# A change to a kernel

A Trainium2 kernel in raw Bass. Each change is traced through the code before it is run; then its result is given, and at the end why.

## The inputs

The reference program's inputs, by name, type and shape:

~~~text
L0_attn_hidden: float32 [8, 512, 128]
L0_attn_Wq: float32 [128, 128]
L0_attn_Wk: float32 [128, 128]
L0_attn_Wv: float32 [128, 128]
L0_attn_conv_q: float32 [128, 4]
L0_attn_conv_k: float32 [128, 4]
L0_attn_conv_v: float32 [128, 4]
L0_attn_Wb: float32 [16, 128]
L0_attn_Wa: float32 [16, 128]
L0_attn_A_log: float32 [16]
L0_attn_dt_bias: float32 [16]
L0_attn_Wg: float32 [128, 128]
L0_attn_norm_w: float32 [8]
L0_attn_Wo: float32 [128, 128]
L0_ffn_w_router: float32 [128, 8]
L0_ffn_w_up: float32 [7, 128, 512]
L0_ffn_w_gate: float32 [7, 128, 512]
L0_ffn_w_down: float32 [7, 512, 128]
L0_ffn_ws_up: float32 [128, 512]
L0_ffn_ws_gate: float32 [128, 512]
L0_ffn_ws_down: float32 [512, 128]
L1_attn_Wq: float32 [128, 128]
L1_attn_bq: float32 [128]
L1_attn_Wk: float32 [128, 128]
L1_attn_bk: float32 [128]
L1_attn_Wv: float32 [128, 128]
L1_attn_bv: float32 [128]
L1_attn_Wo: float32 [128, 128]
L1_attn_bo: float32 [128]
L1_attn_nrope_freq: float32 [1]
L1_ffn_W_r: float32 [128, 128]
L1_ffn_W_k: float32 [128, 128]
L1_ffn_W_v: float32 [128, 128]
L1_ffn_mu_r: float32 [128]
L1_ffn_mu_k: float32 [128]
~~~

## The kernel

This version passes the check below. Parts that the changes do not touch are left out, as marked.

~~~python
from contextlib import ExitStack
import numpy as np
import concourse.bass as bass
from concourse import mybir
F32 = mybir.dt.float32
I32 = mybir.dt.int32
ALU = mybir.AluOpType
ACT = mybir.ActivationFunctionType
AX_X = mybir.AxisListType.X
P = 128
BANK = 512
class Core:
    def __init__(self, nc, ctx):
        self.nc, self.ctx, self.sems = nc, ctx, []
    def sb(self, name, shape, dt=F32, ctx=None):
        return (ctx or self.ctx).enter_context(self.nc.sbuf_tensor(name, shape, dt))
    def sem(self, name):
        self.sems.append(self.nc.alloc_semaphore(name))
        return self.sems[-1]
    def end_layer_part(self):
        self.nc.clear_and_free_semaphores(self.sems)
        self.nc.all_engine_barrier()
        self.sems = []
def bc(ap, axis, n):
    shape = list(ap.shape)
    shape.insert(axis, n)
    return ap.unsqueeze(axis).to_broadcast(shape)
def delta_in(core, g, din):
    nc, B, T = core.nc, g.B, g.T
    TB = T // P
# ... lines 31 to 37 stand in the diff
        sb = lambda n, s, dt=F32: core.sb(n, s, dt, ctx)
        w_rows = sb("A_w_rows", [P, 5, P])
        wba_rows = sb("A_wba_rows", [P, P])
        conv = sb("A_conv", [P, 3, KC])
        taps = sb("A_taps", [P, KC, P])
        wT = sb("A_wT", [P, 4 + KC, P])
        wbaT = sb("A_wbaT", [P, P])
        stats = sb("A_stats", [P, g.NT, 6])
        mv = sb("A_mv", [P, g.NT, 2])
        rstd = sb("A_rstd", [P, g.NT])
# ... lines 48 to 70 stand in the diff
                def load_x(b):
                    sp.dma_start(x[:, b * TB:(b + 1) * TB, :],
                                 x_rows_dram[:, b * TB:(b + 1) * TB, :]).then_inc(s_x[b], 16)
                load_x(0)
                for i, n in enumerate(("Wq", "Wk", "Wv", "Wg", "Wo")):
                    sp.dma_start(w_rows[:, i, :], din["L0_attn_" + n]).then_inc(s_w, 16)
                sp.wait_ge(s_zero, 1)
                sp.dma_start(wba_rows[0:g.NH, :], din["L0_attn_Wb"]).then_inc(s_w, 16)
                sp.dma_start(wba_rows[g.NH:NB2, :], din["L0_attn_Wa"]).then_inc(s_w, 16)
                for i, n in enumerate("qkv"):
                    sp.dma_start(conv[:, i, :], din["L0_attn_conv_" + n]).then_inc(s_w, 16)
                for b in range(1, B):
                    load_x(b)
                for dst, n, times in ((g.norm_w, "norm_w", g.NH), (g.A_log, "A_log", B), (g.dt_bias, "dt_bias", B)):
                    sp.dma_start(dst[:, :], bc(din["L0_attn_" + n], 0, times)).then_inc(s_small, 16)
                for b in range(B):
                    rows = slice(b * g.NH, (b + 1) * g.NH)
# ... lines 88 to 100 stand in the diff
            def _(pool):
                nc.gpsimd.memset(wba_rows[:, :], 0.0).then_inc(s_zero, 1)
                nc.gpsimd.memset(g.ident[:, :], 0.0).then_inc(s_pad, 1)
                pool.wait_ge(s_pad, 1)
                nc.gpsimd.affine_select(out=g.ident[:, :], in_=g.ident[:, :], compare_op=ALU.not_equal,
                                        fill=1.0, base=0, pattern=[[-1, P]],
                                        channel_multiplier=1).then_inc(s_id, 1)
                nc.gpsimd.memset(xnT[:, :, 0:KC - 1], 0.0).then_inc(s_pad, 1)
                for t in range(0, g.NT, 2):
                    if t % (g.NT // 2) == 0:
                        pool.wait_ge(s_rstd, t // (g.NT // 2) + 1)
                    nc.gpsimd.tensor_scalar(xn[:, t, :], x[:, t, :], mv[:, t, 0:1], rstd[:, t:t + 1],
                                            ALU.subtract, ALU.mult).then_inc(s_xnp, 1)
            @block.vector
            def _(dve):
                v = nc.vector
                def statistics(h):
                    for t in range(h * g.NT // 2, (h + 1) * g.NT // 2):
                        if t % TB == 0:
                            dve.wait_ge(s_x[t // TB], 16)
                        v.bn_stats(stats[:, t, :], x[:, t, :]).then_inc(s_st, 1)
                        if t % TB > 0:
                            dve.wait_ge(s_st, t)
                            v.bn_aggr(mv[:, t - 1, :], stats[:, t - 1, :]).then_inc(s_mv, 1)
                        if t % TB == TB - 1:
                            dve.wait_ge(s_st, t + 1)
                            v.bn_aggr(mv[:, t, :], stats[:, t, :]).then_inc(s_mv, 1)
                def normalize(h):
                    sl = slice(h * g.NT // 2, (h + 1) * g.NT // 2)
                    dve.wait_ge(s_std, h + 1)
                    v.reciprocal(rstd[:, sl], rstd[:, sl]).then_inc(s_rstd, 1)
                    dve.wait_ge(s_rstd, h + 1)
                    for t in range(sl.start + 1, sl.stop, 2):
                        v.tensor_scalar(xn[:, t, :], x[:, t, :], mv[:, t, 0:1], rstd[:, t:t + 1],
                                        ALU.subtract, ALU.mult).then_inc(s_xnv, 1)
                statistics(0)
                dve.wait_ge(s_w, 16 * 10)
                for j in range(KC):
                    v.tensor_scalar(taps[:, j, :], w_rows[:, 2, :], conv[:, 2, j:j + 1], None, ALU.mult).then_inc(s_tap, 1)
                normalize(0)
                statistics(1)
                dve.wait_ge(s_wtr, 1)
                v.tensor_copy(wT[:, 0:4, :], bank(2)).then_inc(s_wev, 1)
                dve.wait_ge(s_wtr, 2)
                v.tensor_copy(wT[:, 4:, :], bank(3)).then_inc(s_wev, 1)
                dve.wait_ge(s_wtr, 3)
                v.tensor_copy(g.woT[:, :], bank(4)[:, 0:P]).then_inc(s_wev, 1)
                v.tensor_copy(wbaT[:, :], bank(4)[:, P:2 * P]).then_inc(s_wev, 1)
                normalize(1)
                for b in range(B):
                    outputs = range(2 if folded(b) else 3)
                    for step in range(1, KC):
                        j = KC - 1 - step
                        for i in outputs:
                            c = convs_before(b) + i
                            if step == 1:
# ... lines 157 to 165 stand in the diff
                def std(h):
                    sl = slice(h * g.NT // 2, (h + 1) * g.NT // 2)
# ... lines 168 to 216 stand in the diff
                pe.wait_ge(s_id, 1)
                pe.wait_ge(s_w, 16 * 10)
                for i in range(4):
                    tr = nc.tensor.transpose(bank(2)[:, i * P:(i + 1) * P], w_rows[:, i, :], g.ident[:, :])
                tr.then_inc(s_wtr, 1)
                pe.wait_ge(s_tap, KC)
                for j in range(KC):
                    tr = nc.tensor.transpose(bank(3)[:, j * P:(j + 1) * P], taps[:, j, :], g.ident[:, :])
# ... lines 225 to 260 stand in the diff
    def __call__(self, ins):
        ins.then_inc(self.sem, 1)
        self.n += 1
        self.eng.wait_ge(self.sem, self.n)
def delta_rule(core, g):
    nc, T, D = core.nc, g.T, g.D
    bank = g.bank
    C = 4
    N = T // C
    NB = 16
    M = N // NB
    TC = NB * C
    RP = NB // 2
    SR = 3 * NB
    NP = C * C
    W_OF = [C - d for d in range(C)]
    PREP = 6 + 2 * C
    STEPS = PREP + 2 * C
    PLACE_AT = [PREP // 2 + 2 + i for i in range(C)]
    qk_at = [NB * sum(W_OF[:d]) for d in range(C)]
    kk_at = [None] + [NB * (sum(W_OF) + sum(W_OF[1:d])) for d in range(1, C)]
    with ExitStack() as ctx:
        sb = lambda n, s, dt=F32: core.sb(n, s, dt, ctx)
        kd = sb("B_kd", [P, 2, D, NB, C])
        W = sb("B_W", [P, 2, NB, C, D])
        U = sb("B_U", [P, 2, NB, C, D])
        V = sb("B_V", [P, 2, NB, C, D])
        S = sb("B_S", [P, SR, D, D])
        QK = sb("B_QK", [P, M, NB * NP])
        T2 = sb("B_T2", [P, NB, C - 2])
        T3 = sb("B_T3", [P, 3, NB])
        TW, TU = sb("B_TW", [P, NB, C, C]), sb("B_TU", [P, NB, C, C])
        P1 = sb("B_P1", [P, 2 * RP, C, D, D + 1])
        P2 = sb("B_P2", [P, 2, D * D, C + 1])
        PQ = sb("B_PQ", [P, D, NB * NP])
        XP = sb("B_XP", [P, C * (C + 1) // 2, 2 * D, NB])
        OT = sb("B_OT", [P, 2, D + C, C, NB, D])
        Gam = sb("B_Gam", [P, N])
        kdc, qgc, nbg = sb("B_kdc", [P, N, C]), sb("B_qgc", [P, N, C]), sb("B_nbg", [P, N, C])
        rq, rk = sb("B_rq", [P, T]), sb("B_rk", [P, T])
        ms = rq
        early = OT[:, :, :, :, :, :].rearrange("p a x i n v -> p (a x i n v)")
        E = early[:, 0:C * T].rearrange("p (e t) -> p e t", e=C)
        G = early[:, C * T:2 * C * T].rearrange("p (e t) -> p e t", e=C)
        a_ex, a_s, a_s2, a_p = (early[:, (2 * C + i) * T:(2 * C + i + 1) * T] for i in range(4))
        sqq = early[:, 0:D * T].rearrange("p (d t) -> p d t", d=D)
        sqk = P1[:, :, :, :, :].rearrange("p n i v x -> p (n i v x)")[:, 0:D * T].rearrange("p (d t) -> p d t", d=D)
        zabs = a_p
        cfs = early[:, (2 * C + 4) * T - T:(2 * C + 4) * T]
        (s_dve, s_sq, s_ss, s_z, s_ee, s_ea, s_G, s_E, s_rt, s_sig, s_cf) = (core.sem("B_" + n) for n in (
            "dve", "squares", "norms", "z", "exp_z", "exp_A", "G", "E", "roots", "beta", "coefficients"))
        (s_p1, s_r1, s_p2, s_r2, s_dec, s_ur) = (core.sem("B_" + n) for n in (
            "P1", "R1", "P2", "R2", "decayed", "u_in_ring"))
        (s_pq, s_pqs, s_qk, s_kd, s_prep, s_xp, s_xs, s_w, s_u) = (core.sem("B_" + n) for n in (
            "pq", "pq_summed", "qk", "kd", "prep", "x_products", "x_summed", "w_placed", "u_placed"))
        (s_qg, s_op, s_os, s_oe, s_osq, s_ms, s_rms, s_o, s_pool) = (core.sem("B_" + n) for n in (
            "qg", "o_products", "o_summed", "o_placed", "o_squared", "ms", "rms", "o", "pool"))
        blocks = lambda ap: ap.rearrange("p d (n c) -> p d n c", c=C)
        q4, k4, v4, E4, G4 = (blocks(a) for a in (g.q[:, :, :], g.k, g.v[:, :, :], E, G))
        b3, rq3, rk3 = (a[:, :].rearrange("p (n c) -> p n c", c=C) for a in (g.beta, rq, rk))
        osq = g.q[:, :, :]
        def pairs(ap, at, w):
            return ap[:, at:at + NB * w].rearrange("p (n i) -> p n i", i=w)
        def chunk_pairs(ap, at, w):
            return ap[:, :, at:at + NB * w].rearrange("p m (n i) -> p m n i", i=w)
        with nc.Block() as block:
            @block.tensor
            def _(pe):
                for i in range(2):
                    for d in range(D):
                        if d == 0:
                            pe.wait_ge(s_sq, 2 * i + 1)
                        if d == D // 2:
                            pe.wait_ge(s_sq, 2 * i + 2)
                        mm = nc.tensor.matmul(bank(6 + i), g.ident[:, :], (sqq, sqk)[i][:, d, :],
                                              start=(d == 0), stop=(d == D - 1))
                    mm.then_inc(s_ss, 1)
                def sum_pairs(m):
                    pe.wait_ge(s_pq, m + 1)
                    if m >= 2:
                        pe.wait_ge(s_qk, m - 1)
                    for d in range(D):
                        mm = nc.tensor.matmul(bank(m % 2)[:, 0:NB * NP], g.ident[:, :], PQ[:, d, :],
                                              start=(d == 0), stop=(d == D - 1))
                    mm.then_inc(s_pqs, 1)
                def sum_x(m, i):
# ... lines 347 to 351 left out
                    for j in range(i + 1):
                        mm = nc.tensor.matmul(bank(2 + n % 2)[:, 0:2 * D * NB], g.ident[:, :],
                                              XP[:, i * (i + 1) // 2 + j, :, :].rearrange("p x n -> p (x n)"),
                                              start=(j == 0), stop=(j == i))
                    mm.then_inc(s_xs, 1)
                def sum_o(m):
# ... lines 358 to 360 left out
                    for x in range(D + C):
                        i0 = max(x - D, 0)
                        mm = nc.tensor.matmul(bank(4 + m % 2)[:, i0 * NB * D:], g.ident[:, :],
                                              OT[:, m % 2, x, i0:, :, :].rearrange("p i n v -> p (i n v)"),
                                              start=(x == 0), stop=(x == D + C - 1))
                    mm.then_inc(s_os, 1)
# ... lines 367 to 434 left out
            def _(act):
# ... lines 436 to 451 left out
                def place_x(m, i):
# ... lines 453 to 458 left out
                    nc.scalar.copy(W[:, m % 2, :, i, :], src[:, :, 0:D]).then_inc(s_w, 1)
                    nc.scalar.copy(U[:, m % 2, :, i, :], src[:, :, D:]).then_inc(s_u, 1)
                def u_to_ring(h):
# ... lines 462 to 466 left out
                    nc.scalar.copy(P1[:, n0:n0 + RP, :, :, D].rearrange("p n i v -> p (n i v)"),
                                   U[:, m % 2, n0:n0 + RP, :, :].rearrange("p n i v -> p (n i v)")).then_inc(s_ur, 1)
                def decay(n):
                    act.wait_ge(s_r2, n + 1)
                    nc.scalar.activation(P2[:, n % 2, :, C], S[:, n % SR, :, :].rearrange("p k v -> p (k v)"),
                                         ACT.Copy, scale=Gam[:, n:n + 1]).then_inc(s_dec, 1)
                def place_o(m):
# ... lines 474 to 476 left out
                    for i in range(C):
                        nc.scalar.copy(blocks(g.o[:, :, :])[:, :, m * NB:(m + 1) * NB, i],
# ... lines 479 to 502 left out
            def _(dve):
# ... lines 504 to 556 left out
                v.nop().then_inc(s_cf, 1)
                def wait_prep(m, step):
                    dve.wait_ge(s_prep, m * PREP + min(step, PREP))
                def prep(m, step):
# ... lines 561 to 563 left out
                    if step > 0:
                        wait_prep(m, step)
                    if step == 0:
# ... lines 567 to 571 left out
                    elif step == 1:
                        ins = v.tensor_tensor(T2[:, :, :], T2[:, :, :], kk[2], ALU.add)
                    elif step == 2:
                        ins = v.tensor_tensor(T3[:, 0, :], kk[2][:, :, 1], kk[1][:, :, 0], ALU.mult)
                    elif step == 3:
                        ins = v.tensor_tensor(T3[:, 1, :], kk[1][:, :, 2], T2[:, :, 0], ALU.mult)
                    elif step == 4:
                        ins = v.tensor_tensor(T3[:, 0, :], T3[:, 0, :], T3[:, 1, :], ALU.add)
                    elif step == 5:
                        ins = v.tensor_tensor(T3[:, 2, :], T3[:, 0, :], kk[3][:, :, 0], ALU.add)
                    elif step < PREP:
                        dst, src = ((TW, nbg), (TU, b3))[(step - 6) % 2]
                        d = (step - 6) // 2
                        if d == 0:
                            ins = v.tensor_copy(diag(dst[:, :, :, :], 0), src[:, at, :])
                        else:
                            t = (kk[1], T2[:, :, :], T3[:, 2:3, :].rearrange("p o n -> p n o"))[d - 1]
                            ins = v.tensor_tensor(diag(dst[:, :, :, :], d), t, src[:, at, 0:C - d], ALU.mult)
                    else:
                        i, u = divmod(step - PREP, 2)
# ... lines 592 to 605 left out
                for step in range(STEPS):
                    prep(0, step)
                v.memset(S[:, 0, :, :], 0.0).then_inc(s_r2, 1)
                for n in range(N):
                    m, b = divmod(n, NB)
# ... lines 611 to 645 left out
def delta_out(core, g):
    nc = core.nc
    T, B = g.T, g.B
    with ExitStack() as ctx:
        oT = core.sb("C_oT", [P, B, T], F32, ctx)
        zero = core.sb("C_zero", [P, P], F32, ctx)
        s_x, s_zero, s_filled = core.sem("C_x_loaded"), core.sem("C_zero"), core.sem("C_filled")
        s_oT = [core.sem(f"C_oT{b}") for b in range(B)]
        s_g, s_mm, s_add = (core.sem("C_" + n) for n in ("gated", "mm", "added"))
        with nc.Block() as block:
# ... lines 656 to 669 left out
            def _(dve):
                for b in range(B):
                    dve.wait_ge(s_oT[b], 16)
                    nc.vector.scalar_tensor_tensor(out=oT[:, b, :], in0=oT[:, b, :], scalar=g.norm_w[:, :],
                                                   in1=g.gateT[:, b, :], op0=ALU.mult, op1=ALU.mult).then_inc(s_g, 1)
                dve.wait_ge(s_x, 16)
                for b in range(B):
                    dve.wait_ge(s_mm, b + 1)
# ... lines 678 to 680 left out
            def _(pe):
                for b in range(B):
                    pe.wait_ge(s_g, b + 1)
                    for t in range(4):
                        mm = nc.tensor.matmul(g.bank(b)[:, t * P:(t + 1) * P], oT[:, b, t * P:(t + 1) * P],
                                              g.woT[:, :], start=True, stop=True)
                    mm.then_inc(s_mm, 1)
def layer_norm(core, g, name, xn, xT, pad):
    nc, TB = core.nc, g.T // P
    with ExitStack() as ctx:
# ... lines 691 to 693 left out
        s_st, s_mv, s_std, s_rstd, s_xn, s_tr, s_ev, s_pad = (
            core.sem(f"{name}_{n}") for n in ("stats", "mv", "std", "rstd", "xn", "tr", "evac", "pad"))
        with nc.Block() as block:
            @block.gpsimd
            def _(pool):
                if pad:
                    nc.gpsimd.memset(xT[:, :, 0:pad], 0.0).then_inc(s_pad, 1)
            @block.vector
            def _(dve):
# ... lines 703 to 710 left out
                for t in range(g.NT):
                    nc.vector.tensor_scalar(xn[:, t, :], g.x[:, t, :], mv[:, t, 0:1], rstd[:, t:t + 1],
                                            ALU.subtract, ALU.mult).then_inc(s_xn, 1)
            @block.scalar
            def _(act):
                act.wait_ge(s_mv, g.NT)
                nc.scalar.activation(rstd[:, :], mv[:, :, 1], ACT.Sqrt, bias=g.eps5[:, :]).then_inc(s_std, 1)
                for b in range(g.B):
                    act.wait_ge(s_tr, b + 1)
                    nc.scalar.copy(xT[:, b, pad:], g.bank(b)).then_inc(s_ev, 1)
            @block.tensor
            def _(pe):
                for b in range(g.B):
                    for t in range(TB):
                        pe.wait_ge(s_xn, b * TB + t + 1)
                        tr = nc.tensor.transpose(g.bank(b)[:, t * P:(t + 1) * P], xn[:, b * TB + t, :],
                                                 g.ident[:, :])
                    tr.then_inc(s_tr, 1)
def moe(core, g, din):
    nc, T, B, NT = core.nc, g.T, g.B, g.NT
    E = din["L0_ffn_w_router"].shape[1]
# ... lines 732 to 736 left out
    with ExitStack() as ctx:
        sb = lambda n, s, dt=F32: core.sb(n, s, dt, ctx)
        xn, xT = sb("M_xn", [P, NT, P]), sb("M_xT", [P, B, T])
        layer_norm(core, g, "M_ln", xn, xT, 0)
# ... lines 741 to 745 left out
        slot = sb("M_slot", [P, NT], I32)
        tile_expert = sb("M_tile_expert", [1, NS], I32)
        s_wr, s_ws, s_wx = (core.sem("M_" + n) for n in ("router_loaded", "shared_loaded", "experts_loaded"))
        with ExitStack() as rctx:
            rb = lambda n, s, dt=F32: core.sb(n, s, dt, rctx)
            route(core, g, din, rb, xT, w_r, weight, slot, tile_expert, E, NS, ALPHA, s_wr)
        experts(core, g, din, sb, xn, xT, w_up, w_gate, w_down, ws_up, ws_gate, ws_down,
                slot, tile_expert, weight, NX, HID, HC, NS, s_ws, s_wx)
def route(core, g, din, rb, xT, w_r, weight, slot, tile_expert, E, NS, ALPHA, s_wr):
    nc, NT, T = core.nc, g.NT, g.T
# ... lines 756 to 766 left out
    s_c, s_lg, s_ex, s_sub, s_oh, s_cnt, s_dve = (
        core.sem("R_" + n) for n in ("const", "logits", "exp", "sub", "onehot", "count", "dve"))
    with nc.Block() as block:
# ... lines 770 to 784 left out
        def _(pe):
            pe.wait_ge(s_wr, 16)
            for t in range(NT):
                b, o = t // 4, t % 4 * P
                mm = nc.tensor.matmul(g.bank(0)[:, t * E:(t + 1) * E], xT[:, b, o:o + P], w_r[:, :],
                                      start=True, stop=True)
            mm.then_inc(s_lg, 1)
# ... lines 792 to 801 left out
        def _(dve):
# ... lines 803 to 823 left out
            while w < NT:
                dst = cum[i % 2]
                do(v.tensor_copy(dst[:, 0:w, :], src[:, 0:w, :]))
                do(v.tensor_tensor(dst[:, w:, :], src[:, w:, :], src[:, 0:NT - w, :], ALU.add))
                src, i, w = dst, i + 1, 2 * w
# ... lines 829 to 832 left out
            while w < E:
                dst = end[i % 2]
                do(v.tensor_copy(dst[:, 0:w], esrc[:, 0:w]))
                do(v.tensor_tensor(dst[:, w:], esrc[:, w:], esrc[:, 0:E - w], ALU.add))
                esrc, i, w = dst, i + 1, 2 * w
# ... lines 838 to 848 left out
            do(v.tensor_copy(slot[:, :], slot_f[:, :]))
def experts(core, g, din, sb, xn, xT, w_up, w_gate, w_down, ws_up, ws_gate, ws_down,
            slot, tile_expert, weight, NX, HID, HC, NS, s_ws, s_wx):
    nc, T, B, NT = core.nc, g.T, g.B, g.NT
    bank = g.bank
# ... lines 854 to 860 left out
    s_sc, s_ld = core.sem("X_scattered"), core.sem("X_sorted_loaded")
    s_up, s_gt, s_silu, s_h, s_y, s_yadd = (core.sem("X_s_" + n) for n in ("up", "gate", "silu", "h", "y", "yadd"))
    s_xt, s_xe, s_eu, s_eg, s_es, s_eh, s_et, s_ee, s_ey, s_ye, s_yo, s_gi = (
        core.sem("X_e_" + n) for n in ("xT", "xT_evac", "up", "gate", "silu", "h", "hT", "hT_evac", "y",
                                       "y_evac", "y_written", "gathered"))
    xs_dram = g.sorted_x
    s_fin = core.sem("X_added")
    with nc.Block() as block:
# ... lines 869 to 886 left out
        def _(pool):
            for t in range(NT):
                nc.gpsimd.indirect_dma_start(xs_dram, bass.IndirectOffsetOnAxis(slot[:, t:t + 1], 0),
                                             xn[:, t, :], None).then_inc(s_sc, 16)
            pool.wait_ge(s_sc, 16 * NT)
            pool.wait_ge(s_yo, 16 * NS)
            for t in range(NT):
                nc.gpsimd.indirect_dma_start(xn[:, t, :], None, g.sorted_y[0:NS * P, :],
                                             bass.IndirectOffsetOnAxis(slot[:, t:t + 1], 0)).then_inc(s_gi, 16)
            pool.wait_ge(s_gi, 16 * NT)
        @block.tensor
        def _(pe):
            pe.wait_ge(s_ws, 48)
            def shared_down(b):
# ... lines 901 to 903 left out
                for t in range(T // P):
                    for c in range(HC):
                        mm = nc.tensor.matmul(bank(4 + b % 2)[:, t * P:(t + 1) * P],
                                              hT[:, b % 2, c, t * P:(t + 1) * P], ws_down[:, c, :],
                                              start=(c == 0), stop=(c == HC - 1))
                mm.then_inc(s_y, 1)
# ... lines 910 to 925 left out
            def x_columns(q):
                if q >= 1:
                    pe.wait_ge(s_xe, q)
                for t in range(4):
                    tr = nc.tensor.transpose(bank(4)[:, t * P:(t + 1) * P], xd[:, q * 4 + t, :], g.ident[:, :])
                tr.then_inc(s_xt, 1)
            def h_columns(j):
# ... lines 933 to 935 left out
                for c in range(HC):
                    tr = nc.tensor.transpose(bank(5 + j % 2)[:, c * P:(c + 1) * P], h[:, j % 2, c * P:(c + 1) * P],
                                             g.ident[:, :])
                tr.then_inc(s_et, 1)
            def down(j, e):
# ... lines 941 to 943 left out
                for c in range(HC):
                    mm = nc.tensor.matmul(bank(7)[:, 0:P], eT[:, j % 2, c * P:(c + 1) * P],
                                          w_down[:, bass.ds(e * (HC * P) + c * P, P)],
                                          start=(c == 0), stop=(c == HC - 1))
                mm.then_inc(s_ey, 1)
            x_columns(0)
            experts_of = {}
            for j in range(NS):
                if j % 4 == 0 and j // 4 + 1 < NG:
                    if j >= 4:
                        pe.wait_ge(s_ey, j - 2)
                    x_columns(j // 4 + 1)
# ... lines 956 to 972 left out
        def _(act):
            for n in range(B * HC):
# ... lines 975 to 977 left out
                nc.scalar.activation(sg[:, n % 2, :], bank(2 + n % 2), ACT.Silu).then_inc(s_silu, 1)
            act.wait_ge(s_h, B * HC)
            def x_evac(q):
# ... lines 981 to 983 left out
                nc.scalar.copy(xdT[:, q % 2, :], bank(4)).then_inc(s_xe, 1)
            def y_evac(j):
                act.wait_ge(s_ey, j + 1)
                act.wait_ge(s_xt, j // 4 + 1)
                nc.scalar.copy(xd[:, j, :], bank(7)[:, 0:P]).then_inc(s_ye, 1)
            x_evac(0)
            for j in range(NS):
# ... lines 991 to 995 left out
                nc.scalar.activation(sg[:, j % 2, :], bank(2 + j % 2), ACT.Silu).then_inc(s_es, 1)
                if j >= 1:
# ... lines 998 to 1000 left out
                    nc.scalar.copy(eT[:, (j - 1) % 2, :], bank(5 + (j - 1) % 2)).then_inc(s_ee, 1)
# ... lines 1002 to 1005 left out
            nc.scalar.copy(eT[:, (NS - 1) % 2, :], bank(5 + (NS - 1) % 2)).then_inc(s_ee, 1)
# ... lines 1007 to 1013 left out
        def _(dve):
# ... lines 1015 to 1034 left out
            for t in range(NT):
                v.scalar_tensor_tensor(out=g.x[:, t, :], in0=xn[:, t, :], scalar=weight[:, t:t + 1],
                                       in1=g.x[:, t, :], op0=ALU.mult, op1=ALU.add).then_inc(s_fin, 1)
def attention(core, g, din):
    nc, T, B, NT = core.nc, g.T, g.B, g.NT
    bank = g.bank
# ... lines 1041 to 1047 left out
    with ExitStack() as ctx:
        sb = lambda n, s, dt=F32: core.sb(n, s, dt, ctx)
# ... lines 1050 to 1055 left out
        with ExitStack() as pctx:
# ... lines 1057 to 1068 left out
            s_w, s_b, s_rot, s_dve, s_act = (core.sem("T_" + n) for n in ("w", "b", "rot", "dve", "act"))
            s_io, s_mm, s_t, s_q, s_vm, s_ve = (core.sem("T_" + n) for n in ("iota", "mm", "t", "q", "vmm", "vevac"))
            s_f1, s_f2, s_f3, s_z, s_tab, s_bo = (core.sem("T_" + n) for n in ("f1", "f2", "f3", "zero", "tab", "bo"))
            with nc.Block() as block:
                @block.sync
                def _(sp):
                    for i, n in enumerate(("Wq", "Wk", "Wv")):
# ... lines 1076 to 1080 left out
                    for i, n in enumerate(("bq", "bk")):
# ... lines 1082 to 1118 left out
                def _(act):
# ... lines 1120 to 1125 left out
                    nc.scalar.activation(freq[:, 3:4], ch[:, 0:1], ACT.Exp, scale=freq[:, 2:3]).then_inc(s_act, 1)
                    act.wait_ge(s_tab, 1)
                    nc.scalar.activation(sin[:, 1, :], ang[:, :], ACT.Sin).then_inc(s_act, 1)
                    nc.scalar.activation(sq[:, :], ang[:, :], ACT.Sin, scale=0.5).then_inc(s_act, 1)
                @block.vector
                def _(dve):
# ... lines 1132 to 1139 left out
                    v.nop().then_inc(s_rot, 1)
# ... lines 1141 to 1156 left out
                    v.nop().then_inc(s_f3, 1)
                    dve.wait_ge(s_act, 1)
# ... lines 1159 to 1162 left out
                    dve.wait_ge(s_act, 3)
# ... lines 1164 to 1171 left out
                    for b in range(B):
                        for i in range(2):
                            n = b * 2 + i
                            dve.wait_ge(s_mm, 2 * n + 1)
# ... lines 1176 to 1179 left out
                            dve.wait_ge(s_mm, 2 * n + 2)
# ... lines 1181 to 1187 left out
                def _(pe):
                    pe.wait_ge(s_rot, 1)
                    for b in range(B):
                        for i in range(2):
                            for k in range(2):
# ... lines 1193 to 1195 left out
                                nc.tensor.matmul(bank(2 * i + k), w[:, i + 3 * k, :], xT[:, b, :],
                                                 start=True, stop=True).then_inc(s_mm, 1)
                        if b >= 2:
                            pe.wait_ge(s_ve, b - 1)
                        for t in range(KT):
                            mm = nc.tensor.matmul(bank(4 + b % 2)[:, t * P:(t + 1) * P],
                                                  xT[:, b, t * P:(t + 1) * P], w[:, 2, :], start=True, stop=True)
                        mm.then_inc(s_vm, 1)
        with ExitStack() as actx:
            ab = lambda n, s, dt=F32: core.sb(n, s, dt, actx)
            pr = ab("U_p", [P, 3, T])
            pT = ab("U_pT", [P, 2, T])
            nmax, ssum = ab("U_nmax", [P, B * NHD * KT]), ab("U_sum", [P, B * NHD * KT])
            oT = ab("U_oT", [P, 2, T])
            s_sc, s_mx, s_ex, s_pt, s_pe, s_pv, s_rc, s_or, s_ot, s_oe, s_y, s_ya = (
                core.sem("U_" + n) for n in ("scores", "max", "exp", "pT", "pT_evac", "pv", "recip", "o", "oT",
                                             "oT_evac", "y", "added"))
            N = B * NHD * KT
            def where(n):
                b, rest = divmod(n, NHD * KT)
                qt, h = divmod(rest, NHD)
                return b, h, qt
            with nc.Block() as block:
                @block.tensor
                def _(pe):
# ... lines 1221 to 1226 left out
                    def turn(n):
# ... lines 1228 to 1230 left out
                        for c in range(KT):
                            tr = nc.tensor.transpose(bank(3 + n % 2)[:, c * P:(c + 1) * P],
                                                     pr[:, n % 3, c * P:(c + 1) * P], g.ident[:, :])
                        tr.then_inc(s_pt, 1)
                    def values(n):
# ... lines 1236 to 1239 left out
                        for c in range(KT):
                            mm = nc.tensor.matmul(bank(5 + n % 2)[:, 0:P], pT[:, n % 2, c * P:(c + 1) * P],
                                                  vr[:, b * KT + c, :], start=(c == 0), stop=(c == KT - 1))
                        mm.then_inc(s_pv, 1)
# ... lines 1244 to 1260 left out
                def o_evac(act, t):
                    act.wait_ge(s_ot, t + 1)
                    nc.scalar.copy(oT[:, t % 2, 0:P], bank(7)[:, 0:P]).then_inc(s_oe, 1)
# ... lines 1264 to 1305 left out
def channel_mix(core, g, din, out):
    nc, T, B, NT = core.nc, g.T, g.B, g.NT
    bank = g.bank
    KT = T // P
    with ExitStack() as ctx:
        sb = lambda n, s, dt=F32: core.sb(n, s, dt, ctx)
        xn = sb("D_xn", [P, NT, P])
        xT = sb("D_xT", [P, B, 1 + T])
        layer_norm(core, g, "D_ln", xn, xT, 1)
        w, wT = sb("D_w", [P, 3, P]), sb("D_wT", [P, 3, P])
# ... lines 1316 to 1319 left out
        s_w, s_mu, s_wt, s_we, s_im = (core.sem("D_" + n) for n in ("w", "mu", "wT", "wT_evac", "imu"))
        s_pv, s_mx, s_k, s_r, s_rel, s_ka, s_sig, s_v, s_rv, s_o = (
            core.sem("D_" + n) for n in ("prev", "mixed", "k", "r", "relu", "kact", "sig", "v", "rv", "o"))
        s_out = g.s_out
        out_v = out.rearrange("b (t p) c -> b p t c", p=P)
        with nc.Block() as block:
            @block.sync
            def _(sp):
                for i, n in enumerate(("W_r", "W_k", "W_v")):
# ... lines 1329 to 1336 left out
            def _(pe):
                pe.wait_ge(s_w, 48)
                for i in range(3):
                    tr = nc.tensor.transpose(bank(0)[:, i * P:(i + 1) * P], w[:, i, :], g.ident[:, :])
                tr.then_inc(s_wt, 1)
                pe.wait_ge(s_we, 1)
                def values(b):
# ... lines 1344 to 1346 left out
                    for t in range(KT):
                        mm = nc.tensor.matmul(bank(4 + b % 2)[:, t * P:(t + 1) * P], ka[:, b % 2, t * P:(t + 1) * P],
                                              wT[:, 2, :], start=True, stop=True)
                    mm.then_inc(s_v, 1)
                for b in range(B):
# ... lines 1352 to 1355 left out
                    nc.tensor.matmul(bank(b % 2), wT[:, 1, :], mix[:, b % 2, 1, :], start=True, stop=True).then_inc(s_k, 1)
                    for t in range(KT):
                        mm = nc.tensor.matmul(bank(2 + b % 2)[:, t * P:(t + 1) * P],
                                              mix[:, b % 2, 0, t * P:(t + 1) * P], wT[:, 0, :], start=True, stop=True)
                    mm.then_inc(s_r, 1)
# ... lines 1361 to 1363 left out
            def evac(act, b):
# ... lines 1365 to 1373 left out
            def _(act):
                act.wait_ge(s_im, 1)
                for b in range(B):
# ... lines 1377 to 1379 left out
                    for i in range(2):
                        nc.scalar.activation(mix[:, b % 2, i, :], xT[:, b, 0:T], ACT.Copy,
                                             scale=imu[:, i:i + 1]).then_inc(s_pv, 1)
                    if b >= 1:
                        evac(act, b - 1)
                evac(act, B - 1)
# ... lines 1386 to 1391 left out
            def _(dve):
# ... lines 1393 to 1396 left out
                v.tensor_copy(wT[:, :, :].rearrange("p a c -> p (a c)"), bank(0)[:, 0:3 * P]).then_inc(s_we, 1)
                def gate(b):
                    dve.wait_ge(s_v, b + 1)
                    dve.wait_ge(s_sig, b + 1)
                    if b >= 2:
                        dve.wait_ge(s_o, b - 1)
                    v.tensor_tensor(rv[:, b % 2, :], r[:, b % 2, :], bank(4 + b % 2), ALU.mult).then_inc(s_rv, 1)
                for b in range(B):
# ... lines 1405 to 1410 left out
                    if b >= 2:
                        gate(b - 2)
                act_k(dve, B - 1)
                gate(B - 2)
                gate(B - 1)
# ... lines 1416 to 1424 left out
def build(nc, din, out):
    ctx = ExitStack()
    with ctx:
        core = Core(nc, ctx)
        g = Globals()
        g.B, g.T, H = din["L0_attn_hidden"].shape
# ... lines 1431 to 1433 left out
        g.KC = din["L0_attn_conv_q"].shape[1]
# ... lines 1435 to 1437 left out
        g.bank = lambda i: psum[i][:, :]
# ... lines 1439 to 1442 left out
        s_eps = core.sem("eps")
# ... lines 1444 to 1453 left out
        with ExitStack() as actx:
            sb = lambda n, s: core.sb(n, s, F32, actx)
            g.woT, g.norm_w = sb("woT", [P, P]), sb("norm_w", [P, 1])
            g.gateT = sb("gateT", [P, g.B, g.T])
# ... lines 1458 to 1494 left out
~~~

## The check

Each version is built for the chip and then run in the instruction-level simulator with its race detector on. The run must end, and the outputs must be finite and agree with the reference within bounds. A version can fail by a data race, a semaphore race, a deadlock, NaN or inf, wrong values, a read of memory that it has not written, or a refusal by the build. The simulator fills memory that was never written with NaN and refuses most reads of bytes that still belong to an earlier tile.

## Change 1, to the kernel above

~~~diff
--- before.py
+++ after.py
@@ -31,7 +31,11 @@
     KC = g.KC
     NB2 = 2 * g.NH
     bank = g.bank
-    NOUT, RING = 5, 6
+    ring = lambda n: bank(2 + n % 6)
+    pair = lambda n: bank(n % 2)
+    tiles_at = lambda b: max(3 * b - 2, 0)
+    gate_at = lambda b: 3 * b + (2 if b + 1 < B else 1)
+    SLOTS = 9
     folded = lambda b: b % 2 == 1
     convs_before = lambda b: 3 * b - b // 2
     with ExitStack() as ctx:
@@ -48,23 +52,21 @@
         x = sb("A_x", [P, g.NT, P])
         xn = sb("A_xn", [P, g.NT, P])
         xnT = sb("A_xnT", [P, B, KC - 1 + T])
-        proj = sb("A_proj", [P, 6, T])
+        proj = sb("A_proj", [P, SLOTS, T])
         ab = sb("A_ab", [NB2, 2, T])
         s_x = [core.sem(f"A_x_loaded{b}") for b in range(B)]
         s_w, s_small, s_id, s_zero = (core.sem("A_" + n) for n in ("w_loaded", "small_loaded", "identity", "zeros"))
         s_st, s_mv, s_std, s_rstd = (core.sem("A_" + n) for n in ("stats", "mv", "std", "rstd"))
-        s_xnp, s_xnv, s_tr, s_ev, s_pad = (core.sem("A_" + n) for n in ("xn_pool", "xn_dve", "tr", "evac", "pad"))
+        s_xnp, s_xnv, s_pad = (core.sem("A_" + n) for n in ("xn_pool", "xn_dve", "pad"))
         s_tap, s_wtr, s_wev = (core.sem("A_" + n) for n in ("tap", "wtr", "wevac"))
-        s_mm, s_first, s_step, s_conv, s_fv, s_gate, s_act, s_abc = (core.sem("A_" + n) for n in (
-            "mm", "first_tap", "conv_step", "convolved", "folded_v", "gate", "act", "abcopy"))
-        s_outs = [core.sem(f"A_moved{i}") for i in range(6)]
+        s_mm, s_pair, s_read, s_first, s_step, s_conv, s_fv, s_act = (core.sem("A_" + n) for n in (
+            "mm", "pair", "pair_read", "first_tap", "conv_step", "convolved", "folded_v", "act"))
+        s_outs = [core.sem(f"A_moved{i}") for i in range(SLOTS)]
         s_abm = [core.sem(f"A_abmoved{i}") for i in range(2)]
         x_rows_dram = g.x_dram.rearrange("b t c -> (b t) c").rearrange("(n p) c -> p n c", p=P)
         def taken(n):
-            b, i = divmod(n, NOUT)
-            if i < 2 or (i == 2 and not folded(b)):
-                return s_conv, convs_before(b) + i + 1
-            return ((s_fv, (b + 1) // 2), (s_gate, b + 1), (s_abc, b + 1))[i - 2]
+            b, i = divmod(n, 3)
+            return (s_fv, (b + 1) // 2) if i == 2 and folded(b) else (s_conv, convs_before(b) + i + 1)
         with nc.Block() as block:
             @block.sync
             def _(sp):
@@ -88,13 +90,13 @@
                     for i, dst in enumerate((g.q, g.k, g.v)):
                         n = b * 3 + i
                         sp.wait_ge(s_act, n + 1)
-                        sp.dma_start(dst[rows, :, :], proj[:, n % 6, :]).then_inc(s_outs[n % 6], 16)
-                    sp.wait_ge(s_abc, b + 1)
+                        sp.dma_start(dst[rows, :, :], proj[:, n % SLOTS, :]).then_inc(s_outs[n % SLOTS], 16)
+                    sp.wait_ge(s_read, gate_at(b) + 2)
                     sp.dma_start(g.beta[rows, :], ab[0:g.NH, b % 2, :]).then_inc(s_abm[b % 2], 16)
                     sp.dma_start(g.z[rows, :], ab[g.NH:, b % 2, :]).then_inc(s_abm[b % 2], 16)
                 sp.wait_ge(s_small, 16 * 3)
-                for s in s_outs:
-                    sp.wait_ge(s, 16 * (3 * B // 6))
+                for i, s in enumerate(s_outs):
+                    sp.wait_ge(s, 16 * ((3 * B - i + SLOTS - 1) // SLOTS))
                 for s in s_abm:
                     sp.wait_ge(s, 16 * B)
             @block.gpsimd
@@ -157,9 +159,9 @@
                                 dve.wait_ge(s_first, c + 1)
                             else:
                                 dve.wait_ge(s_step, (KC - 2) * convs_before(b) + (step - 2) * len(outputs) + i + 1)
-                            acc = proj[:, (b * 3 + i) % 6, step:]
+                            acc = proj[:, (b * 3 + i) % SLOTS, step:]
                             v.scalar_tensor_tensor(
-                                out=acc, in0=bank(2 + (b * NOUT + i) % RING)[:, 0:T - step], scalar=conv[:, i, j:j + 1],
+                                out=acc, in0=ring(b * 3 + i)[:, 0:T - step], scalar=conv[:, i, j:j + 1],
                                 in1=acc, op0=ALU.mult, op1=ALU.add).then_inc(s_conv if step == KC - 1 else s_step, 1)
             @block.scalar
             def _(act):
@@ -168,49 +170,50 @@
                     act.wait_ge(s_mv, sl.stop)
                     nc.scalar.activation(rstd[:, sl], mv[:, sl, 1], ACT.Sqrt, bias=g.eps5[:, :]).then_inc(s_std, 1)
                 def x_columns(b):
-                    act.wait_ge(s_tr, b + 1)
-                    nc.scalar.copy(xnT[:, b, KC - 1:], bank(b % 2)).then_inc(s_ev, 1)
+                    r = tiles_at(b)
+                    act.wait_ge(s_pair, r + 1)
+                    nc.scalar.copy(xnT[:, b, KC - 1:], pair(r)).then_inc(s_read, 1)
+                def gate(b):
+                    act.wait_ge(s_pair, gate_at(b) + 1)
+                    nc.scalar.activation(g.gateT[:, b, :], pair(gate_at(b)), ACT.Silu).then_inc(s_read, 1)
+                def beta_and_decay(b):
+                    act.wait_ge(s_pair, gate_at(b) + 2)
+                    if b >= 2:
+                        act.wait_ge(s_abm[b % 2], 32 * (b // 2))
+                    nc.scalar.copy(ab[:, b % 2, :], pair(gate_at(b) + 1)[0:NB2, :]).then_inc(s_read, 1)
                 def first_taps(b):
                     for i in range(2 if folded(b) else 3):
-                        m, n = b * 3 + i, b * NOUT + i
+                        n = b * 3 + i
                         act.wait_ge(s_mm, n + 1)
-                        if m >= 6:
-                            act.wait_ge(s_outs[m % 6], 16 * (m // 6))
-                        nc.scalar.activation(proj[:, m % 6, :], bank(2 + n % RING), ACT.Copy,
+                        if n >= SLOTS:
+                            act.wait_ge(s_outs[n % SLOTS], 16 * (n // SLOTS))
+                        nc.scalar.activation(proj[:, n % SLOTS, :], ring(n), ACT.Copy,
                                              scale=conv[:, i, KC - 1:KC]).then_inc(s_first, 1)
                 def activate(b):
                     for i in range(3):
-                        m, n = b * 3 + i, b * NOUT + i
-                        slot = proj[:, m % 6, :]
+                        n = b * 3 + i
+                        slot = proj[:, n % SLOTS, :]
                         if i == 2 and folded(b):
                             act.wait_ge(s_mm, n + 1)
-                            if m >= 6:
-                                act.wait_ge(s_outs[m % 6], 16 * (m // 6))
-                            nc.scalar.activation(slot, bank(2 + n % RING), ACT.Silu).then_inc(s_fv, 1)
+                            if n >= SLOTS:
+                                act.wait_ge(s_outs[n % SLOTS], 16 * (n // SLOTS))
+                            nc.scalar.activation(slot, ring(n), ACT.Silu).then_inc(s_fv, 1)
                             act.wait_ge(s_fv, (b + 1) // 2)
                             nc.scalar.nop().then_inc(s_act, 1)
                         else:
                             act.wait_ge(s_conv, convs_before(b) + i + 1)
                             nc.scalar.activation(slot, slot, ACT.Silu).then_inc(s_act, 1)
-                def gate_and_decay(b):
-                    n = b * NOUT + 3
-                    act.wait_ge(s_mm, n + 1)
-                    nc.scalar.activation(g.gateT[:, b, :], bank(2 + n % RING), ACT.Silu).then_inc(s_gate, 1)
-                    act.wait_ge(s_mm, n + 2)
-                    if b >= 2:
-                        act.wait_ge(s_abm[b % 2], 32 * (b // 2))
-                    nc.scalar.copy(ab[:, b % 2, :], bank(2 + (n + 1) % RING)[0:NB2, :]).then_inc(s_abc, 1)
                 std(0)
                 x_columns(0)
                 std(1)
-                x_columns(1)
                 for b in range(B):
                     first_taps(b)
+                    if b + 1 < B:
+                        x_columns(b + 1)
+                    gate(b)
                     if b >= 1:
                         activate(b - 1)
-                    gate_and_decay(b)
-                    if b + 2 < B:
-                        x_columns(b + 2)
+                    beta_and_decay(b)
                 activate(B - 1)
             @block.tensor
             def _(pe):
@@ -225,36 +228,40 @@
                 tr.then_inc(s_wtr, 1)
                 nc.tensor.transpose(bank(4)[:, 0:P], w_rows[:, 4, :], g.ident[:, :])
                 nc.tensor.transpose(bank(4)[:, P:2 * P], wba_rows[:, :], g.ident[:, :]).then_inc(s_wtr, 1)
+                def free(r):
+                    if r >= 2:
+                        pe.wait_ge(s_read, r - 1)
                 def x_columns(b):
-                    if b >= 2:
-                        pe.wait_ge(s_ev, b - 1)
+                    r = tiles_at(b)
+                    free(r)
                     pe.wait_ge(s_xnp, (b + 1) * TB // 2)
                     pe.wait_ge(s_xnv, (b + 1) * TB // 2)
                     for t in range(TB):
-                        tr = nc.tensor.transpose(bank(b % 2)[:, t * P:(t + 1) * P], xn[:, b * TB + t, :],
+                        tr = nc.tensor.transpose(pair(r)[:, t * P:(t + 1) * P], xn[:, b * TB + t, :],
                                                  g.ident[:, :])
-                    tr.then_inc(s_tr, 1)
+                    tr.then_inc(s_pair, 1)
                 x_columns(0)
-                x_columns(1)
                 pe.wait_ge(s_wev, 4)
                 pe.wait_ge(s_pad, 2)
                 for b in range(B):
-                    pe.wait_ge(s_ev, b + 1)
-                    for i in range(NOUT):
-                        n = b * NOUT + i
-                        if n >= RING:
-                            pe.wait_ge(*taken(n - RING))
-                        o = bank(2 + n % RING)
+                    pe.wait_ge(s_read, tiles_at(b) + 1)
+                    for i in range(3):
+                        n = b * 3 + i
+                        if n >= 6:
+                            pe.wait_ge(*taken(n - 6))
                         if i == 2 and folded(b):
                             for j in range(KC):
-                                mm = nc.tensor.matmul(o, wT[:, 4 + j, :], xnT[:, b, j:j + T],
+                                mm = nc.tensor.matmul(ring(n), wT[:, 4 + j, :], xnT[:, b, j:j + T],
                                                       start=(j == 0), stop=(j == KC - 1))
                         else:
-                            mm = nc.tensor.matmul(o, wT[:, i, :] if i < 4 else wbaT[:, :], xnT[:, b, KC - 1:],
-                                                  start=True, stop=True)
+                            mm = nc.tensor.matmul(ring(n), wT[:, i, :], xnT[:, b, KC - 1:], start=True, stop=True)
                         mm.then_inc(s_mm, 1)
-                    if b + 2 < B:
-                        x_columns(b + 2)
+                    if b + 1 < B:
+                        x_columns(b + 1)
+                    for i, w in enumerate((wT[:, 3, :], wbaT[:, :])):
+                        r = gate_at(b) + i
+                        free(r)
+                        nc.tensor.matmul(pair(r), w, xnT[:, b, KC - 1:], start=True, stop=True).then_inc(s_pair, 1)
 class Chain:
     def __init__(self, eng, sem):
         self.eng, self.sem, self.n = eng, sem, 0
~~~

### Trace

1. Hunks in order.
- Hunk 1 replaces `NOUT, RING` with `ring` (banks 2–7), `pair` (banks 0–1), `tiles_at`, `gate_at` and `SLOTS = 9`.
- Hunk 2 grows `A_proj` from 6 to 9 slots. It drops `s_tr, s_ev, s_gate, s_abc`, adds `s_pair, s_read`, makes 9 `s_outs`, and rewrites `taken`.
- Hunk 3 (SP) uses slots mod 9, waits on `s_read` before the beta/z stores, and has new final counts.
- Hunk 4 (DVE) uses `ring(b * 3 + i)` and slots mod 9.
- Hunk 5 (ACT) reads xn tiles, gate and beta/decay from `pair`, in a new order.
- Hunk 6 (PE) adds `free(r)`; the ring carries only q, k, v; gate and ba matmuls go to `pair`.

2. Numbering of the pair sequence. `tiles_at(b) = max(3b-2, 0)` gives 0, 1, 4, 7. `gate_at(b) = 3b+2` gives 2, 5, 8, with the ba output one later: 3, 6, 9. At the last batch the offset is 1, so gate is 3B-2 and ba is 3B-1, while ba of batch B-2 is 3B-3. The sequence is 0..3B-1 with no gap or repeat.

3. Does PE issue in that order? It issues `x_columns(0)` (r=0), then per batch `x_columns(b+1)`, gate, ba: r=1,2,3, then 4,5,6; the last batch has no tiles and issues 3B-2, 3B-1. Each r increments `s_pair` once, on its last instruction. The Trainium skill states that matmuls complete in program order, so `s_pair >= r+1` means output r is complete.

4. Does ACT read in that order? `x_columns(0)` reads r=0; batch 0 reads x_columns(1) r=1, gate(0) r=2, beta(0) r=3; batch 1 reads r=4, r=5, then `activate(0)`, then r=6. The last batch reads 3B-2, then 3B-1. Every `s_read` increment is on an ACT instruction reading that output, and the skill gives ACT a strict FIFO queue. Only ACT increments `s_read` and only PE `s_pair`, so no count mixes different engines.

5. Can PE overwrite a bank still being read? `free(r)` waits `s_read >= r-1`, meaning reads 0..r-2 are done, and r-2 is the previous user of bank r%2. For r=2: wait 1, tiles 0 read. For r=6: wait 5, r=4 read. For r=3B-1: wait 3B-2, covering 3B-3, which is beta(B-2). Reads and writes that do overlap are on opposite banks. The `s_read` wait closes the collision question.

6. Ring reuse. `n = 3b+i`, and n>=6 waits `taken(n-6)`. n=6 waits `s_conv >= 1`; n=8 waits `s_conv >= 3`; n=9 (old n=3, b=1) waits `convs_before(1)+0+1 = 4`; n=11 (old n=5, folded) waits `s_fv >= 1`. The `s_conv` increment comes on DVE's last step, after DVE has waited `s_first >= c+1`, so ACT's earlier read of that bank is covered too. The folded output is read by ACT alone, and `s_fv` is on that read. Banks 2–4 also held weight transposes; `pe.wait_ge(s_wev, 4)` still precedes the first ring matmul.

7. `s_mm` now counts only ring outputs, one per n; the gate and ba matmuls increment `s_pair` instead. The waits in `first_taps` and `activate` use `n + 1` with the new n. These agree.

8. Is `xnT` written before its reads? PE waits `s_read >= tiles_at(b)+1` at the top of each batch: b=0 needs 1, b=1 needs 2, b=2 needs 5. Each is the count after the ACT copy of that batch. The gate and ba matmuls read the same batch after that wait. Padding columns are covered by `s_pad` 2.

9. Deadlock question, batch 0: PE does ring n=0..2, tiles 1 (free has no wait), gate r=2 (needs read 1), ba r=3 (needs read 2). ACT does first_taps(0) after `s_mm` 1..3, then copies r=1, reads r=2, then r=3. Each side supplies the next. PE's tiles 1 need `s_xnp` and `s_xnv` of 4; any second-half tiles need DVE's `normalize(1)`, which precedes its convolutions and needs `std(1)`, issued by ACT before the loop. `x_columns(0)` precedes `std(1)` on ACT, but needs only first-half normalization.

10. Deadlock, middle: PE batch 3 n=11 needs `s_fv` 1 from `activate(1)` in ACT iteration 2, behind first_taps(2), x_columns(3) r=7 and gate(2) r=8. PE issues those in batch 2; r=7 needs reads through 5, r=8 through 6, and r=6 is beta(1), at the end of ACT iteration 1. Last: r=3B-2 needs gate(B-2), r=3B-1 needs beta(B-2), both in iteration B-2. No cycle appears.

11. Slots. Batch 3's n=9 reuses slot 0 after `s_outs[0] >= 16`, the store of n=0. SP issues that after `activate(0)` in ACT iteration 1, two iterations earlier. The folded v at n=11 waits `s_outs[2] >= 16`. One transfer per slot semaphore is in flight at a time, so a full 16 means landed.

12. SP's beta/z wait: `s_read >= gate_at(b)+2`. For b=0 that is 4, the count after beta(0); for the last it is 3B, the total. `ab[:, b % 2]` reuse waits `s_abm` at 32*(b//2), and SP's stores for b-2 depend on `activate(b-2)`, run in iteration b-1. This is satisfiable.

13. Final counts: with B=4, slots 0–2 give (12-i+8)//9 = 2 and slots 3–8 give 1, total 12. With B=8, slots 0–5 give 3 and 6–8 give 2, total 24. Exact.

14. Removed waits: old `s_ev` guarded xnT and banks 0–1, now `s_read`; `s_gate` and `s_abc` guarded ring banks that gate and ba no longer use; `s_abc` for SP is replaced in step 12. No remaining `delta_in` line names a dropped semaphore.

15. Operands: `wT[:, 3, :]` is Wg, the fourth in the load order; `wbaT` is a full 128-column stationary. Output is T columns in one bank, as the earlier matmuls. DVE still has one PSUM tensor input. Growth is three slots of T floats, 6 KiB per partition if T is 512, and net one semaphore; the total cannot be formed from the printed lines.

16. No step found a fault. The riskiest access is PE writing gate and ba into the tile banks while ACT still drains them; `pe.wait_ge(s_read, r - 1)` closes it, with matching orders on both engines. The forecast is a pass; residual doubt is SBUF space.

Verdict before the run: it passes the check (chance of passing: 91 in 100).

### Result

The version passed the check.

## Why change 1 passed

A near version failed with a semaphore race:

~~~text
SemaphoreRace: Activation (I-605) waits for semaphore $125 A_pair >= 22, which can be met by PE (I-785) (incremented it to 22) and also by PE (I-796) (incremented it to 23): on hardware the wait may pass after either.
~~~

From that version to this one (the hunks that bear on the fault; 2 others are left out):

~~~diff
--- before.py
+++ after.py
@@ -34,4 +34,6 @@
     ring = lambda n: bank(2 + n % 6)
     pair = lambda n: bank(n % 2)
+    tiles_at = lambda b: max(3 * b - 2, 0)
+    gate_at = lambda b: 3 * b + (2 if b + 1 < B else 1)
     SLOTS = 9
     folded = lambda b: b % 2 == 1
@@ -169,15 +171,15 @@
                     nc.scalar.activation(rstd[:, sl], mv[:, sl, 1], ACT.Sqrt, bias=g.eps5[:, :]).then_inc(s_std, 1)
                 def x_columns(b):
-                    r = max(3 * b - 2, 0)
+                    r = tiles_at(b)
                     act.wait_ge(s_pair, r + 1)
                     nc.scalar.copy(xnT[:, b, KC - 1:], pair(r)).then_inc(s_read, 1)
                 def gate(b):
-                    act.wait_ge(s_pair, 3 * b + 3)
-                    nc.scalar.activation(g.gateT[:, b, :], pair(3 * b + 2), ACT.Silu).then_inc(s_read, 1)
+                    act.wait_ge(s_pair, gate_at(b) + 1)
+                    nc.scalar.activation(g.gateT[:, b, :], pair(gate_at(b)), ACT.Silu).then_inc(s_read, 1)
                 def beta_and_decay(b):
-                    act.wait_ge(s_pair, 3 * b + 4)
+                    act.wait_ge(s_pair, gate_at(b) + 2)
                     if b >= 2:
                         act.wait_ge(s_abm[b % 2], 32 * (b // 2))
-                    nc.scalar.copy(ab[:, b % 2, :], pair(3 * b + 3)[0:NB2, :]).then_inc(s_read, 1)
+                    nc.scalar.copy(ab[:, b % 2, :], pair(gate_at(b) + 1)[0:NB2, :]).then_inc(s_read, 1)
                 def first_taps(b):
                     for i in range(2 if folded(b) else 3):
@@ -209,7 +211,4 @@
                     if b + 1 < B:
                         x_columns(b + 1)
-                    else:
-                        act.wait_ge(s_pair, 3 * b + 2)
-                        nc.scalar.nop().then_inc(s_read, 1)
                     gate(b)
                     if b >= 1:
@@ -246,5 +245,5 @@
                 pe.wait_ge(s_pad, 2)
                 for b in range(B):
-                    pe.wait_ge(s_read, max(3 * b - 1, 1))
+                    pe.wait_ge(s_read, tiles_at(b) + 1)
                     for i in range(3):
                         n = b * 3 + i
@@ -260,8 +259,6 @@
                     if b + 1 < B:
                         x_columns(b + 1)
-                    else:
-                        nc.tensor.nop().then_inc(s_pair, 1)
                     for i, w in enumerate((wT[:, 3, :], wbaT[:, :])):
-                        r = 3 * b + 2 + i
+                        r = gate_at(b) + i
                         free(r)
                         nc.tensor.matmul(pair(r), w, xnT[:, b, KC - 1:], start=True, stop=True).then_inc(s_pair, 1)
~~~

The weak point is the count on `s_pair`: ACT treats `s_pair >= r+1` as "output r is complete". This holds because every increment now sits on a PE matmul, or on the last transpose of a group. The Trainium skill's tensor-engine page says these start and complete in program order.

In the near version the last batch had `nc.tensor.nop().then_inc(s_pair, 1)` in place of a tile group. The message's count of 23 equals `3 * b + 2` at b=7, so B is 8 and I-796 is likely this nop. The wait for 22 is `3 * b + 4` at b=6, in `beta_and_decay(6)`; I-785 is likely its matmul.

The PSUM page states the rule: a nop runs on the sequencer, which waits only for dispatch of earlier instructions, so its increment is no completion signal. The nop could supply the 22nd increment while the batch-6 matmul was still in flight, letting ACT read `pair(21)` early. Before it PE waited for `s_read >= 20` and for `taken(...)`; neither proves r=21 complete.

`gate_at` ends with `(2 if b + 1 < B else 1)`, which closes the gap in the numbering, so no filler is needed on either engine. The matching `nc.scalar.nop().then_inc(s_read, 1)` also went; no run shows whether it would have raced alone.

On a chip. No chip run of this version is shown, and a pass in the simulator leaves that open.

The trace in hindsight. The forecast was right. Step 3 decided it: each r raises `s_pair` once, on its last engine instruction, and these complete in program order. Step 2's gapless numbering is what makes that possible.

Step 4's "no count mixes different engines" is true but would not suffice: the near version's two increments were both on PE. The trace passed over the surviving `nc.scalar.nop().then_inc(s_act, 1)`; `act.wait_ge(s_fv, (b + 1) // 2)` before it covers the folded read and, through ACT's FIFO, the earlier activations. The pass settles step 15's doubt about SBUF space for this build. Step 9's count of 4 assumes T is 512.

To carry over. When a change shares one counting semaphore among several PE outputs, check that every increment is ordered after the earlier increments or after the waits that count them, and that a filler nop which keeps the numbering regular has a wait or an explicit drain before it that gives this order.
